# A change to a kernel

A Trainium2 kernel in raw Bass. Each change is traced through the code before it is run; then its result is given, and at the end why.

## The inputs

From the reference program:

~~~python
kernel_name = 'mk_adaln_d1_jaxref_r8_401119'
_drawn_inputs = setup_inputs
def setup_inputs(seed: int=0):
    np.random.seed(seed)
    _w = jnp.asarray
    def _L0_attn_setup():
        import jax, jax.numpy as jnp
        import numpy as np
        B, SQ, H = (2, 256, 256)
        NH = 16
        HN = H // NH
        key = jax.random.key(seed)
        ks = jax.random.split(key, 6)
        query = jax.random.normal(ks[0], (B, SQ, H), dtype=jnp.float32)
        k_in = jax.random.normal(ks[1], (B, SQ, H), dtype=jnp.float32)
        v_in = jax.random.normal(ks[2], (B, SQ, H), dtype=jnp.float32)
        Wqkv = jax.random.normal(ks[3], (3 * H, H), dtype=jnp.float32) * (1.0 / np.sqrt(H))
        Wproj = jax.random.normal(ks[4], (H, H), dtype=jnp.float32) * (1.0 / np.sqrt(H))
        bproj = jnp.zeros((H,), dtype=jnp.float32)
        return {'query': query, 'key': k_in, 'value': v_in, 'Wqkv': Wqkv, 'Wproj': Wproj, 'bproj': bproj}
    _L0_attn_in = _L0_attn_setup()
    def _L0_ffn_setup():
        import jax, jax.numpy as jnp
        import numpy as np
        TOP_K = 2
        key = jax.random.key(seed)
        ks = jax.random.split(key, 4)
        G, S, F, E, H = (4, 256, 256, 8, 256)
        return {'x': jax.random.normal(ks[0], (G, S, F), dtype=jnp.float32), 'router_logits': jax.random.normal(ks[1], (F, E), dtype=jnp.float32) * 0.02, 'gating_einsum': jax.random.normal(ks[2], (E, 2, H, F), dtype=jnp.float32) * 0.02, 'linear': jax.random.normal(ks[3], (E, H, F), dtype=jnp.float32) * 0.02, 'per_expert_scale': jnp.ones((E,), dtype=jnp.float32), 'router_scale': jnp.ones((F,), dtype=jnp.float32)}
    _L0_ffn_in = _L0_ffn_setup()
    _L0_c = _w((lambda *s: np.random.randn(*s).astype(np.float32) * 0.05)(4, 256))
    _L0_wmod = _w((lambda *s: np.random.randn(*s).astype(np.float32) * 0.05)(256, 6 * 256) * 256 ** (-0.5))
    _d = {'L0_attn_query': _L0_attn_in['query'], 'L0_attn_key': _L0_attn_in['key'], 'L0_attn_value': _L0_attn_in['value'], 'L0_attn_Wqkv': _L0_attn_in['Wqkv'], 'L0_attn_Wproj': _L0_attn_in['Wproj'], 'L0_attn_bproj': _L0_attn_in['bproj'], 'L0_ffn_router_logits': _L0_ffn_in['router_logits'], 'L0_ffn_gating_einsum': _L0_ffn_in['gating_einsum'], 'L0_ffn_linear': _L0_ffn_in['linear'], 'L0_ffn_per_expert_scale': _L0_ffn_in['per_expert_scale'], 'L0_ffn_router_scale': _L0_ffn_in['router_scale'], 'L0_c': _L0_c, 'L0_wmod': _L0_wmod}
    _x0 = _d['L0_attn_query']
    _d['L0_attn_query'] = jax.random.normal(jax.random.fold_in(jax.random.key(seed), 1), (4, 512, 256), dtype=_x0.dtype)
    del _x0
    return _d
def setup_inputs(seed=0):
    import zlib
    import numpy as np
    out = dict(_drawn_inputs(seed))
    spreads = {'L0_attn_bproj': (0.0, 0.326),
     'L0_ffn_per_expert_scale': (1.0, 0.6),
     'L0_ffn_router_scale': (1.0, 0.6)}
    factors = {'L0_ffn_router_logits': 8.0, 'L0_ffn_gating_einsum': 8.0, 'L0_ffn_linear': 8.0}
    for name, (base, spread) in spreads.items():
        noise = np.random.default_rng([zlib.crc32(name.encode()), seed]).standard_normal(out[name].shape)
        drawn = base * np.exp(spread * noise) if base else spread * noise
        out[name] = jnp.asarray(drawn.astype(out[name].dtype))
    for name, factor in factors.items():
        out[name] = (out[name] * factor).astype(out[name].dtype)
    return out
~~~

## The kernel

This version passes the check below. Parts that the changes do not touch are left out, as marked.

~~~python
from contextlib import ExitStack
import concourse.bass as bass
from concourse import mybir
F32 = mybir.dt.float32
BF16 = mybir.dt.bfloat16
U32 = mybir.dt.uint32
I32 = mybir.dt.int32
ACT = mybir.ActivationFunctionType
ALU = mybir.AluOpType
AX = mybir.AxisListType.X
P = 128
B, SQ, H = 4, 512, 256
NH, HN = 16, 16
TB = SQ // P
NT = B * TB
KC = H // P
NQ = B * NH // 4
PR = 6 * HN
MR = 3
E = 8
CAP = (B * SQ * 2 + E * (P - 1)) // P
SEG = B * SQ + P
FULL = B * SQ * 2 // P
DUMMY = E * SEG
ROWS = DUMMY + (CAP - FULL) * P
# ... lines 26 to 31 stand in the diff
    ctx = ExitStack()
    with ctx:
        def sb(name, shape, dt=F32):
            return ctx.enter_context(nc.sbuf_tensor(name, shape, dt))
        def sem(name):
            return ctx.enter_context(nc.semaphore(name))
        def dram(name, shape, dt=F32):
            return nc.dram_tensor(name, shape, dt, kind="Internal").ap()
        qk_d = dram("qk_d", [2, NQ, 3, 64, SQ], BF16)
        ctx_d = dram("ctx_d", [NQ, P, SQ])
        mod_d = dram("mod_d", [B, 6 * H])
        slots_d = dram("slots_d", [ROWS, H])
        made_d = dram("made_d", [CAP * P, H])
        ident = sb("ident", [P, P])
        minus_half = sb("minus_half", [P, 16])
        identb = sb("identb", [P, P], BF16)
        x_sb = sb("x_sb", [P, NT, H])
        w_T = sb("w_T", [P, KC, 3 * H])
        wp_T = sb("wp_T", [P, KC, H])
        lin = sb("lin", [P, E, KC, H])
# ... lines 52 to 61 left out
        mod_b = sb("mod_b", [P, 4, B, H])
        mod_flat = mod_b[:, :, :, :].rearrange("p r b n -> p (r b n)")
        bp_b = sb("bp_b", [P, H])
# ... lines 65 to 73 left out
        wp_g = space[:, 0:8 * H].rearrange("p (b k n) -> p b k n", b=B, k=KC)
        rest = sb("rest", [P, 2, SQ])
# ... lines 76 to 83 left out
        probs = sb("probs", [P, 2, 4 * SQ])
        gate_raw = probs[:, :, :].rearrange("p n x -> p (n x)").rearrange("p (e c f) -> p e c f", e=4, c=4)
        h2 = qst[:, :, :].rearrange("p n x -> p (n x)").bitcast(F32).rearrange("p (n h) -> p n h", n=NT)
# ... lines 87 to 94 stand in the diff
        xsT = late[:, 7 * H:9 * H].rearrange("p (n k x) -> p n k x", n=2, k=KC)
        gelu = late[:, 9 * H:11 * H].rearrange("p (n h) -> p n h", n=2)
        acts = late[:, 11 * H:13 * H].rearrange("p (n h) -> p n h", n=2)
# ... lines 98 to 101 left out
        def small(*shape, dt=F32):
            n = 1
            for d in shape:
                n *= d
            v = area[:, taken[0]:taken[0] + n]
            taken[0] += n
            assert taken[0] <= 8 * H
            v = v if dt == F32 else v.bitcast(dt)
            if len(shape) == 2:
                v = v.rearrange("p (a b) -> p a b", a=shape[0])
# ... lines 112 to 132 stand in the diff
        zeros = sb("zeros", [P, H])
        tab = sb("tab", [1, 2, 40 * E])
        m_rows = sb("m_rows", [P, E * 16])
# ... lines 136 to 142 stand in the diff
        r_scale = sb("r_scale", [P, KC])
        e_scale = sb("e_scale", [P, E])
        ps = ctx.enter_context(nc.psum_tensor("ps", [P, 8, 512], F32))
# ... lines 146 to 149 left out
        bp_loaded = sem("bp_loaded")
        pool_step = sem("pool_step")
# ... lines 152 to 163 left out
        modb_loaded = sem("modb_loaded")
# ... lines 165 to 167 left out
        xn_ready = sem("xn_ready")
# ... lines 169 to 174 left out
        lo_ready = sem("lo_ready")
        qk_stored = [sem(f"qk_stored{n}") for n in range(4)]
# ... lines 177 to 181 left out
        s_reduced = sem("s_reduced")
        split1, split2, split3, m_split = (sem(n) for n in ("split1", "split2", "split3", "m_split"))
        m_turned = sem("m_turned")
        m_evac = sem("m_evac")
        st_ready = sem("st_ready")
        exp_done = sem("exp_done")
        v_staged = sem("v_staged")
# ... lines 189 to 195 stand in the diff
        xb_ready = sem("xb_ready")
        out_stored = sem("out_stored")
# ... lines 198 to 202 left out
        rw_ready = sem("rw_ready")
        const_ready = sem("const_ready")
        wpg_ready = sem("wpg_ready")
        var2_ready, var2_eps, rstd2_ready, nbias2_ready = (sem(n) for n in ("var2_ready", "var2_eps", "rstd2_ready", "nbias2_ready"))
        normed2 = sem("normed2")
        h2_ready = sem("h2_ready")
        ssq_ready, ssq_eps, rrms_ready = (sem(n) for n in ("ssq_ready", "ssq_eps", "rrms_ready"))
        h2_turned, h2T_ready, logit_done, logit_read = (sem(n) for n in ("h2_turned", "h2T_ready", "logit_done", "logit_read"))
        d_ready, e_ready = sem("d_ready"), sem("e_ready")
        chosen_ready, counted, slot_ready = sem("chosen_ready"), sem("counted"), sem("slot_ready")
# ... lines 213 to 222 left out
        squared = sem("squared")
        rows_ready = sem("rows_ready")
        block = ctx.enter_context(nc.Block())
        S_BANK, ST_BANK, PV_BANK, M_BANK = 0, 4, 6, 7
# ... lines 227 to 229 left out
        def _(sp):
# ... lines 231 to 297 left out
            def quad(it, u, more):
                i = 4 * it + u
                if more or u < 3:
                    sp.wait_ge(m_evac, i + 2)
                    load_mrow((u + 1) % 4, (u + 1) % 2)
                if more:
                    sp.wait_ge(st_ready, 16 * i + 16)
                    load_stack(i + 4, u)
                sp.wait_ge(ctx_evac, ONE + i + 1)
                dst = ctx_d[i] if isinstance(i, int) else ctx_d[bass.ds(i, 1)]
                sp.dma_start(dst, ctx_o[:, u % 2, :]).then_inc(ctx_stored[u % 2], 16)
# ... lines 309 to 324 stand in the diff
                sp.dma_start(slots_d[bass.ds(row, P), :], zeros[:, :]).then_inc(pad_stored, 16)
            sp.wait_ge(pad_stored, 16 * (E + CAP - FULL))
            sp.wait_ge(sent, 16 * 2 * NT)
# ... lines 328 to 346 left out
            for n in range(NT):
                sp.wait_ge(out_ready, n + 1)
                sp.dma_start(out_v[n], x_sb[:, n, :]).then_inc(out_stored, 16)
            sp.wait_ge(out_stored, 16 * NT)
        @block.gpsimd
        def _(pool):
            pool.memset(minus_half[:, :], -0.5)
            pool.memset(ident[:, :], 0.0).then_inc(pool_step, 1)
            pool.wait_ge(pool_step, 1)
            pool.affine_select(out=ident[:, :], in_=ident[:, :], compare_op=ALU.not_equal, fill=1.0,
                               base=0, pattern=[[-1, P]], channel_multiplier=1).then_inc(ident_ready, 1)
            pool.wait_ge(ident_ready, 1)
            pool.tensor_copy(identb[:, :], ident[:, :]).then_inc(ident_ready, 1)
            def inverse_deviation(b):
                pool.wait_ge(var_ready, b + 1)
                pool.tensor_scalar(rstd[:, :], mv[:, :, 1], EPS_LN, None, ALU.add).then_inc(var_eps, 1)
                pool.wait_ge(var_eps, b + 1)
                pool.tensor_tensor(rstd[:, :], rstd[:, :], minus_half[:, 0:TB], ALU.pow).then_inc(rstd_ready, 1)
# ... lines 365 to 376 left out
            pool.memset(after_0[:, :], 1.0)
            pool.memset(earlier[:, :], 1.0).then_inc(const_ready, 1)
            pool.wait_ge(const_ready, 1)
# ... lines 380 to 386 stand in the diff
            pool.iota(m_rows[:, :], pattern=[[0, E], [P, 16]], base=0, channel_multiplier=0,
                      allow_small_or_imprecise_dtypes=True).then_inc(const_ready, 1)
            pool.wait_ge(const_ready, 3)
            pool.iota(tab[:, 0, :], pattern=[[1, 40], [0, E]], base=0, channel_multiplier=0,
                      allow_small_or_imprecise_dtypes=True)
            pool.iota(tab[:, 1, :], pattern=[[0, 40], [1, E]], base=0, channel_multiplier=0,
                      allow_small_or_imprecise_dtypes=True).then_inc(const_ready, 1)
# ... lines 394 to 398 left out
            for n in range(4 * B):
# ... lines 400 to 402 left out
                pool.tensor_scalar(pieces[:, n % 4, 1, :], rest[:, n % 2, :], 1.0, None, ALU.mult)\
                    .then_inc(mid_ready, 1)
            def stage_v(i, par2):
                pool.wait_ge(v_init, 2)
                pool.tensor_copy(v_st[:, par2, :], v_all[:, bass.ds(i, 1), :, :].rearrange("p o t c -> p (o t c)"))\
                    .then_inc(v_staged, 1)
            def split_max(j, par2):
                pc = mpc[:, par2, 0:48].rearrange("p (s n) -> p s n", s=MR)
                pool.tensor_tensor(pc[:, 0, :], negm[:, par2, :], ones[:, 0:16], ALU.mult).then_inc(split1, 1)
                pool.wait_ge(split1, j + 1)
                pool.tensor_tensor(mrest[:, par2, :], negm[:, par2, :], pc[:, 0, :], ALU.subtract).then_inc(split2, 1)
                pool.wait_ge(split2, j + 1)
                pool.tensor_tensor(pc[:, 1, :], mrest[:, par2, :], ones[:, 0:16], ALU.mult).then_inc(split3, 1)
                pool.wait_ge(split3, j + 1)
# ... lines 417 to 422 stand in the diff
            def quad(it, u, more):
                i = 4 * it + u
                if more or u < 3:
                    if not more:
                        pool.wait_ge(pv_done, 4 * i)
                    stage_v(i + 1, (u + 1) % 2)
                if more or u < 2:
                    pool.wait_ge(s_reduced, 8 * (i + 3))
                    pool.wait_ge(m_turned, i + 1)
                    split_max(i + 2, u % 2)
# ... lines 433 to 464 stand in the diff
            pool.wait_ge(rows_ready, 1)
            for n in range(2):
                pool.wait_ge(made_stored[n], ONE + 16 * (CAP // 2 + (CAP % 2 if n == 0 else 0)))
# ... lines 468 to 475 left out
        def _(act):
# ... lines 477 to 488 left out
            def evac_hT(b):
# ... lines 490 to 492 left out
                for k in range(KC):
                    last = act.activation(hT[:, b % 2, k, :], ps[:, k, :], ACT.Identity,
                                          bias=modT[:, SA * KC + k, b:b + 1], scale=modT[:, CA * KC + k, b:b + 1])
# ... lines 496 to 533 left out
            def quad(it, u, more):
                i = 4 * it + u
                for k in range(4):
                    if k < 3:
                        exps(i, k + 1)
                    elif more or u < 3:
                        exps(i + 1, 0)
                    if k == 0 and (more or u < 3):
                        evac_m(i + 1, (u + 1) % 2)
                act.wait_ge(ctx_stored[u % 2], ONE + 16 * (2 * it + u // 2))
                evac_ctx(i, u % 2)
            with act.Fori(0, 3) as it:
                for u in range(4):
# ... lines 547 to 582 stand in the diff
            def do_gelu(t, u):
                act.wait_ge(gate_done, t + 1)
                act.activation(gelu[:, u, :], ps[:, 2 + u, 0:H], ACT.Gelu_apprx_tanh).then_inc(gelu_ready, 1)
            def take_made(t, u, before):
                act.wait_ge(down_done, t + 1)
                act.wait_ge(made_stored[u], ONE + 16 * before)
                act.activation(made[:, u, :], ps[:, 4, 0:H], ACT.Copy).then_inc(made_ready, 1)
# ... lines 590 to 599 left out
        def _(dve):
            chain = [0]
            def link(ins):
                chain[0] += 1
                ins.then_inc(dve_chain, 1)
                dve.wait_ge(dve_chain, chain[0])
# ... lines 606 to 655 left out
            def reduce(j, pair, par2):
                dve.wait_ge(s_ready, 8 * j + pair + 1)
                bank = S_BANK + 2 * (pair % 2)
# ... lines 659 to 663 left out
            def quad(it, u):
                j = 4 * it + u + 2
                dve.wait_ge(m_split, j - 1)
                for pair in range(8):
                    reduce(j, pair, u % 2)
            with dve.Fori(0, 3) as it:
                for u in range(4):
# ... lines 671 to 747 stand in the diff
            link(dve.tensor_tensor(fits, over(filled[:, :], 16), m_rows[:, :].rearrange("p (e m) -> p e m", e=E), ALU.is_gt))
            link(dve.reduce_sum(filled[:, :], fits, AX))
            link(dve.tensor_tensor_scan(ends[:, :], ones[:, 0:E], filled[:, :], 0.0, ALU.mult, ALU.add))
            link(dve.tensor_tensor(firsts[:, :], ends[:, :], filled[:, :], ALU.subtract))
            tau, number, mine, use, row = (v.rearrange("o (t e) -> o t e", e=E)
# ... lines 753 to 761 left out
            link(dve.scalar_tensor_tensor(row, all_tiles(shift), -spare, mine, ALU.add, ALU.mult))
            dve.reduce_sum(tab_f[:, 0:40], row, AX)
            link(dve.reduce_sum(tab_f[:, 40:80], use, AX))
# ... lines 765 to 777 stand in the diff
            def do_acts(t, u):
# ... lines 779 to 785 stand in the diff
                    take_actsT(t)
# ... lines 787 to 796 left out
        def _(pe):
# ... lines 798 to 901 left out
            def quad(it, u, more):
                i = 4 * it + u
                ahead = more or u < 2
                if ahead:
                    pe.wait_ge(stack_loaded[(u + 2) % 4], 96 * (it + 1 + (u + 2) // 4))
                for k in range(4):
                    here = k < 3
                    nxt = here or more or u < 3
                    if not here and nxt:
                        pe.wait_ge(mrow_loaded[(u + 1) % 4], 16 * (it + 1 + (u + 1) // 4))
                    args = (i, k + 1, u) if here else (i + 1, 0, (u + 1) % 4)
                    if ahead:
                        s_tile(i + 2, 4 * k, (u + 2) % 4)
                        s_tile(i + 2, 4 * k + 1, (u + 2) % 4)
                    if nxt:
                        st_tile(*args[0:2], 0, args[2])
                        st_tile(*args[0:2], 1, args[2])
                    if k == 0:
                        pe.wait_ge(v_staged, i + 1)
                        pe.wait_ge(ctx_evac, ONE + i)
                    pv(i, k, u % 2)
                    if nxt:
                        st_tile(*args[0:2], 2, args[2])
                        st_tile(*args[0:2], 3, args[2])
                    if ahead:
                        s_tile(i + 2, 4 * k + 2, (u + 2) % 4)
                        s_tile(i + 2, 4 * k + 3, (u + 2) % 4)
                    if k == 0 and (more or u < 3):
                        pe.wait_ge(m_evac, i + 1)
                        turn_m(i + 1, (u + 1) % 2)
            with pe.Fori(0, 3) as it:
                for u in range(4):
# ... lines 934 to 988 stand in the diff
                    last = pe.transpose(ps[:, 0, k * P:(k + 1) * P], xs[:, u, k * P:(k + 1) * P], ident[:, :])
# ... lines 990 to 1039 left out
    for i, (shape, dtype) in enumerate(_OUTS):
# ... lines 1041 to 1046 left out
~~~

## The check

Each version is built for the chip and then run in the instruction-level simulator with its race detector on. The run must end, and the outputs must be finite and agree with the reference within bounds. A version can fail by a data race, a semaphore race, a deadlock, NaN or inf, wrong values, a read of memory that it has not written, or a refusal by the build. The simulator fills memory that was never written with NaN and refuses most reads of bytes that still belong to an earlier tile.

## Change 1, to the kernel above

~~~diff
--- before.py
+++ after.py
@@ -26,6 +26,8 @@
 ONE = 1
 BIG = 32768.0
 EPS_LN, EPS_RMS = 1e-5, 1e-6
+NG = 2
+GT = NT // NG
 SA, CA, GA, SB, CB, GB = range(6)
 def adaln_block(nc, query, w_qkv, w_proj, b_proj, router_w, gating, linear,
                 expert_scale, router_scale, cond, w_mod, out):
@@ -87,8 +89,11 @@
         ctx_o = area[:, 4 * H:8 * H].rearrange("p (n x) -> p n x", n=2)
         v_flat = v_all[:, :, :, :].rearrange("p q t c -> p (q t c)")
         ctx_n = v_flat[:, 0:KC * B * SQ].rearrange("p (k b x) -> p k b x", k=KC, b=B)
-        sums = v_flat[:, KC * B * SQ:2 * KC * B * SQ].rearrange("p (k b x) -> p k b x", k=KC, b=B)
+        sums_0 = v_flat[:, KC * B * SQ:(KC + 1) * B * SQ].rearrange("p (b x) -> p b x", b=B)
+        ranks = v_flat[:, (KC + 1) * B * SQ:(KC + 1) * B * SQ + 2 * GT * E * E].rearrange(
+            "p (n t a b) -> p n t a b", n=2, t=GT, a=E)
         late = kst[:, :, :].rearrange("p n x -> p (n x)").bitcast(F32)
+        sums_1 = late[:, 0:B * SQ].rearrange("p (b x) -> p b x", b=B)
         h2T = late[:, 0:4 * H].rearrange("p (n k x) -> p n k x", n=4, k=KC)
         squares = late[:, 4 * H:5 * H]
         xs = late[:, 5 * H:7 * H].rearrange("p (n h) -> p n h", n=2)
@@ -112,21 +117,21 @@
             if len(shape) == 3:
                 v = v.rearrange("p (a b c) -> p a b c", a=shape[0], b=shape[1])
             return v
-        st2, mv2 = small(TB, 6), small(TB, 2)
-        rstd2, nbias2 = small(TB), small(TB)
+        st2, mv2 = small(NT, 6), small(NT, 2)
+        rstd2, nbias2 = small(NT), small(NT)
         ssq, rrms = small(NT), small(NT)
-        logit, prob, chosen = small(TB, E), small(TB, E), small(TB, E)
-        top, total, guard = small(TB), small(TB), small(TB)
-        above, equal = small(TB, E, E), small(TB, E, E)
-        count, totals, upto, place = small(TB, E), small(E, TB), small(E, TB), small(TB, E)
-        mark, hit = small(TB, E), small(TB, E)
-        start = small(E)
-        hits = small(2, NT, E)
+        logit, prob, chosen = small(NT, E), small(NT, E), small(NT, E)
+        top, total, picked = small(NT), small(NT), small(NT)
+        count, totals, upto, place = small(GT, E), small(E, GT), small(E, GT), small(GT, E)
+        before = small(E, GT)
+        start = before[:, :, 0]
+        marks, hits = small(2, NT, E), small(2, NT, E)
         slot_b = small(2, NT, dt=U32)
         slot_f, slot_w = small(2, NT), small(2, NT)
         slot_i = small(2, NT, dt=U32)
+        above, equal = ranks[:, 0], ranks[:, 1]
         earlier = sb("earlier", [P, E * E])
-        after_0 = sb("after_0", [P, E * TB])
+        after_0 = sb("after_0", [P, E * GT])
         minus_geq = sb("minus_geq", [P, P])
         ones = sb("ones", [P, P])
         seg_0 = sb("seg_0", [P, E])
@@ -136,7 +141,7 @@
         work = v_flat[0:1, 0:3 * 40 * E].rearrange("o (a b) -> o a b", a=3)
         ends, firsts, filled, shift = (sb(n, [P, E]) for n in ("ends", "firsts", "filled", "shift"))
         tab_f = sb("tab_f", [1, 2 * 40])
-        row_shift = sb("row_shift", [P, NT])
+        row_shift = sb("row_shift", [P, 2, NT])
         tab_i = sb("tab_i", [1, 2 * 40], I32)
         run_i = sb("run_i", [1, E], I32)
         r_w = sb("r_w", [P, KC, E])
@@ -189,7 +194,8 @@
         pv_done = sem("pv_done")
         ctx_evac = sem("ctx_evac")
         ctx_stored = [sem(f"ctx_stored{n}") for n in range(2)]
-        ctx_loaded = [sem(f"ctx_loaded{n}") for n in range(B)]
+        ctx_loaded = [sem(f"ctx_loaded{k}") for k in range(KC)]
+        half_ready = sem("half_ready")
         ctx_ready = sem("ctx_ready")
         proj_done = sem("proj_done")
         x1_ready = sem("x1_ready")
@@ -309,16 +315,33 @@
             with sp.Fori(0, 3) as it:
                 for u in range(4):
                     quad(it, u, True)
-            for u in range(4):
+            def load_ctx(kc, first, n, sum_rows):
+                p0 = (first - 8 * kc) * HN
+                for b in range(B):
+                    src = ctx_d[first:first + n, 32 * b:32 * b + HN, :]
+                    sp.dma_start(ctx_n[p0:p0 + n * HN, kc, b, :], src).then_inc(ctx_loaded[kc], 16)
+                    src = ctx_d[first:first + n, 32 * b + HN:32 * b + 2 * HN, :]
+                    sp.dma_start(sum_rows[p0:p0 + n * HN, b, :], src).then_inc(ctx_loaded[kc], 16)
+            def load_ctx_quad(i):
+                p0 = (i - 8) * HN
+                src = ctx_d[i].rearrange("(b s r) x -> s r b x", b=B, s=2)
+                sp.dma_start(ctx_n[p0:p0 + HN, 1, :, :], src[0]).then_inc(ctx_loaded[1], 16)
+                sp.dma_start(sums_1[p0:p0 + HN, :, :], src[1]).then_inc(ctx_loaded[1], 16)
+            def stored(n):
+                for slot in range(2):
+                    sp.wait_ge(ctx_stored[slot], ONE + 16 * ((n + 1 - slot) // 2))
+            quad(3, 0, False)
+            stored(8)
+            sp.wait_ge(v_staged, 12)
+            load_ctx(0, 0, 8, sums_0)
+            quad(3, 1, False)
+            sp.wait_ge(st_ready, 16 * 14)
+            stored(14)
+            load_ctx(1, 8, 6, sums_1)
+            for u in (2, 3):
                 quad(3, u, False)
-            for n in range(2):
-                sp.wait_ge(ctx_stored[n], ONE + 16 * NQ // 2)
-            for b in range(B):
-                for kc in range(KC):
-                    src = ctx_d[8 * kc:8 * kc + 8, 32 * b:32 * b + HN, :]
-                    sp.dma_start(ctx_n[:, kc, b, :], src).then_inc(ctx_loaded[b], 16)
-                    src = ctx_d[8 * kc:8 * kc + 8, 32 * b + HN:32 * b + HN + 1, :].to_broadcast([8, HN, SQ])
-                    sp.dma_start(sums[:, kc, b, :], src).then_inc(ctx_loaded[b], 16)
+                stored(13 + u)
+                load_ctx_quad(12 + u)
             sp.wait_ge(tab_ready, 1)
             for e in range(E):
                 row = sp.value_load(run_i[0:1, e:e + 1], min_val=e * SEG, max_val=e * SEG + B * SQ)
@@ -380,7 +403,7 @@
             pool.affine_select(out=minus_geq[:, :], in_=minus_geq[:, :], compare_op=ALU.is_ge, fill=0.0,
                                base=0, pattern=[[-1, P]], channel_multiplier=1)
             pool.affine_select(out=after_0[:, :], in_=after_0[:, :], compare_op=ALU.is_gt, fill=0.0,
-                               base=0, pattern=[[0, E], [1, TB]], channel_multiplier=0)
+                               base=0, pattern=[[0, E], [1, GT]], channel_multiplier=0)
             pool.affine_select(out=earlier[:, :], in_=earlier[:, :], compare_op=ALU.is_gt, fill=0.0,
                                base=0, pattern=[[1, E], [-1, E]], channel_multiplier=0).then_inc(const_ready, 1)
             pool.wait_ge(const_ready, 2)
@@ -417,6 +440,17 @@
                 pool.tensor_tensor(pc[:, 2, :], mrest[:, par2, :], pc[:, 1, :], ALU.subtract).then_inc(m_split, 1)
             pool.wait_ge(v_evac, 2 * B)
             stage_v(0, 0)
+            pool.wait_ge(modb_loaded, 64)
+            pool.wait_ge(bp_loaded, 16)
+            pool.wait_ge(xn_ready, B)
+            pool.wait_ge(lo_ready, 4 * B)
+            for b in range(B):
+                pool.tensor_tensor(rest[:, 0, 0:H], mod_b[:, 0, b, :], bp_b[:, :], ALU.mult).then_inc(pool_step, 1)
+                pool.wait_ge(pool_step, 2 + b)
+                x_rows = x_sb[:, b * TB:(b + 1) * TB, :]
+                pool.tensor_tensor(x_rows, x_rows, rest[:, 0, 0:H].unsqueeze(1).to_broadcast([P, TB, H]), ALU.add)\
+                    .then_inc(xb_ready, 1)
+                pool.wait_ge(xb_ready, b + 1)
             for j in range(2):
                 pool.wait_ge(s_reduced, 8 * (j + 1))
                 split_max(j, j)
@@ -433,32 +467,35 @@
             with pool.Fori(0, 3) as it:
                 for u in range(4):
                     quad(it, u, True)
-            pool.wait_ge(modb_loaded, 64)
-            pool.wait_ge(bp_loaded, 16)
-            pool.wait_ge(xn_ready, B)
+            for m in range(4):
+                pool.wait_ge(qk_stored[m], 32 * B)
             for u in range(4):
                 quad(3, u, False)
-                pool.tensor_tensor(rest[:, 0, 0:H], mod_b[:, 0, u, :], bp_b[:, :], ALU.mult).then_inc(pool_step, 1)
-                pool.wait_ge(pool_step, 2 + u)
-                for t in range(TB):
-                    last = pool.tensor_tensor(x_sb[:, u * TB + t, :], x_sb[:, u * TB + t, :], rest[:, 0, 0:H], ALU.add)
-                last.then_inc(xb_ready, 1)
-                pool.wait_ge(xb_ready, u + 1)
-                for k in range(KC):
-                    last = pool.tensor_tensor(wp_g[:, u, k, :], wp_T[:, k, :], mod_b[:, 0, u, :], ALU.mult)
-                last.then_inc(wpg_ready, 1)
-                pool.wait_ge(wpg_ready, u + 1)
-            def power(out_, in_, scale, eps, added, ready, b):
+                if u < 2:
+                    for b in range(2 * u, 2 * u + 2):
+                        last = pool.tensor_tensor(wp_g[:, b], wp_T[:, :, :], mod_b[:, 0, b, :].unsqueeze(1).to_broadcast([P, KC, H]), ALU.mult)
+                    last.then_inc(wpg_ready, 1)
+                if u == 2:
+                    pool.wait_ge(ctx_loaded[0], 16 * 2 * B)
+                    for b in range(B):
+                        last = pool.tensor_tensor(ctx_n[:, 0, b, :], ctx_n[:, 0, b, :], sums_0[:, b, :], ALU.divide)
+                    last.then_inc(half_ready, 1)
+            pool.wait_ge(ctx_loaded[1], 16 * (2 * B + 4))
+            for b in range(B):
+                pool.tensor_tensor(ctx_n[:, 1, b, :], ctx_n[:, 1, b, :], sums_1[:, b, :], ALU.divide).then_inc(ctx_ready, 1)
+            def power(out_, in_, scale, eps, added, ready, n):
                 pool.tensor_scalar(out_, in_, scale, eps, ALU.mult, ALU.add).then_inc(added, 1)
-                pool.wait_ge(added, b + 1)
-                pool.tensor_tensor(out_, out_, minus_half[:, 0:TB], ALU.pow).then_inc(ready, 1)
+                pool.wait_ge(added, n)
+                pool.tensor_tensor(out_, out_, minus_half[:, 0:out_.shape[1]], ALU.pow).then_inc(ready, 1)
             for b in range(B):
                 pool.wait_ge(var2_ready, b + 1)
-                power(rstd2, mv2[:, :, 1], 1.0, EPS_LN, var2_eps, rstd2_ready, b)
-                pool.wait_ge(ssq_ready, b + 1)
-                power(rrms[:, b * TB:(b + 1) * TB], ssq[:, b * TB:(b + 1) * TB], 1.0 / H, EPS_RMS, ssq_eps, rrms_ready, b)
-                pool.wait_ge(slot_ready, b + 1)
-                for n in range(b * TB, (b + 1) * TB):
+                power(rstd2[:, b * TB:(b + 1) * TB], mv2[:, b * TB:(b + 1) * TB, 1], 1.0, EPS_LN, var2_eps, rstd2_ready, b + 1)
+            for g in range(NG):
+                if g == NG - 1:
+                    pool.wait_ge(squared, NT)
+                    power(rrms, ssq, 1.0 / H, EPS_RMS, ssq_eps, rrms_ready, 1)
+                pool.wait_ge(slot_ready, g + 1)
+                for n in range(g * GT, (g + 1) * GT):
                     for c in range(2):
                         pool.indirect_dma_start(out=slots_d, out_offset=bass.IndirectOffsetOnAxis(ap=slot_i[:, c, n:n + 1], axis=0),
                                                 in_=h2[:, n, :], in_offset=None).then_inc(sent, 16)
@@ -547,36 +584,43 @@
                     quad(it, u, True)
             for u in range(4):
                 quad(3, u, False)
-            def x1_out(b):
+            def x1_out(pair):
+                act.wait_ge(proj_done, pair + 1)
+                act.activation(x_sb[:, 2 * pair:2 * pair + 2, :], ps[:, pair % 4, :].rearrange("p (n h) -> p n h", n=2),
+                               ACT.Copy).then_inc(x1_ready, 1)
+            def normalise(b):
+                act.wait_ge(nbias2_ready, b + 1)
                 for n in range(b * TB, (b + 1) * TB):
-                    act.wait_ge(proj_done, n + 1)
-                    act.activation(x_sb[:, n, :], ps[:, n % 2, 0:H], ACT.Copy).then_inc(x1_ready, 1)
-            x1_out(0)
-            for b in range(B):
-                act.wait_ge(nbias2_ready, b + 1)
-                for t in range(TB):
-                    last = act.activation(h2[:, b * TB + t, :], x_sb[:, b * TB + t, :], ACT.Identity,
-                                          bias=nbias2[:, t:t + 1], scale=rstd2[:, t:t + 1])
+                    last = act.activation(h2[:, n, :], x_sb[:, n, :], ACT.Identity,
+                                          bias=nbias2[:, n:n + 1], scale=rstd2[:, n:n + 1])
                 last.then_inc(normed2, 1)
-                if b + 1 < B:
-                    x1_out(b + 1)
-                act.wait_ge(h2_ready, b + 1)
-                for t in range(TB):
-                    n = b * TB + t
-                    if n:
-                        act.wait_ge(squared, n)
-                    act.activation(squares, h2[:, n, :], ACT.Square, accum_out=ssq[:, n:n + 1]).then_inc(squared, 1)
-                act.wait_ge(squared, TB * (b + 1))
-                act.activation(guard[:, 0:1], ssq[:, b * TB:b * TB + 1], ACT.Copy).then_inc(ssq_ready, 1)
-                for t in range(TB):
-                    n = b * TB + t
+            def take_h2T(b):
+                for n in range(b * TB, (b + 1) * TB):
                     act.wait_ge(h2_turned, n + 1)
                     if n >= 4:
                         act.wait_ge(logit_done, n - 3)
-                    act.activation(h2T[:, n % 4, :, :], ps[:, 2 + n % 2, 0:H].rearrange("p (k x) -> p k x", k=KC),
+                    act.activation(h2T[:, n % 4, :, :], ps[:, 4 + n % 2, 0:H].rearrange("p (k x) -> p k x", k=KC),
                                    ACT.Copy).then_inc(h2T_ready, 1)
-                act.wait_ge(d_ready, b + 1)
-                act.activation(prob[:, :, :], logit[:, :, :], ACT.Exp).then_inc(e_ready, 1)
+            for pair in range(4):
+                x1_out(pair)
+            normalise(0)
+            normalise(1)
+            x1_out(4)
+            x1_out(5)
+            take_h2T(0)
+            x1_out(6)
+            x1_out(7)
+            normalise(2)
+            take_h2T(1)
+            normalise(3)
+            take_h2T(2)
+            take_h2T(3)
+            for n in range(NT):
+                if n:
+                    act.wait_ge(squared, n)
+                act.activation(squares, h2[:, n, :], ACT.Square, accum_out=ssq[:, n:n + 1]).then_inc(squared, 1)
+            act.wait_ge(d_ready, 1)
+            act.activation(prob[:, :, :], prob[:, :, :], ACT.Exp).then_inc(e_ready, 1)
             def take_xsT(t, u):
                 act.wait_ge(xs_turned, t + 1)
                 act.activation(xsT[:, u, :, :], ps[:, 0, 0:H].rearrange("p (k x) -> p k x", k=KC), ACT.Copy).then_inc(xsT_ready, 1)
@@ -671,77 +715,75 @@
                     quad(it, u)
             for u in range(2):
                 quad(3, u)
-            for b in range(B):
-                dve.wait_ge(ctx_loaded[b], 64)
-                link(dve.reciprocal(sums[:, :, b, :], sums[:, :, b, :]))
-                dve.tensor_tensor(ctx_n[:, :, b, :], ctx_n[:, :, b, :], sums[:, :, b, :], ALU.mult)\
-                   .then_inc(ctx_ready, 1)
             def over(v, n):
                 return v.unsqueeze(2).to_broadcast([P, v.shape[1], n])
             dve.wait_ge(const_ready, 4)
-            link(dve.tensor_copy(start, seg_0[:, :]))
-            for b in range(B):
+            def statistics(b):
+                for n in range(b * TB, (b + 1) * TB):
+                    dve.wait_ge(x1_ready, n // 2 + 1)
+                    last = dve.bn_stats(st2[:, n, :], x_sb[:, n, :])
+                link(last)
+                for n in range(b * TB, (b + 1) * TB):
+                    last = dve.bn_aggr(mv2[:, n, :], st2[:, n, :])
+                last.then_inc(var2_ready, 1)
+            def norm_bias(b):
                 tiles = slice(b * TB, (b + 1) * TB)
-                for t in range(TB):
-                    dve.wait_ge(x1_ready, b * TB + t + 1)
-                    last = dve.bn_stats(st2[:, t, :], x_sb[:, b * TB + t, :])
-                link(last)
-                for t in range(TB):
-                    last = dve.bn_aggr(mv2[:, t, :], st2[:, t, :])
-                last.then_inc(var2_ready, 1)
                 dve.wait_ge(rstd2_ready, b + 1)
-                dve.scalar_tensor_tensor(nbias2, mv2[:, :, 0], -1.0, rstd2, ALU.mult, ALU.mult).then_inc(nbias2_ready, 1)
+                dve.scalar_tensor_tensor(nbias2[:, tiles], mv2[:, tiles, 0], -1.0, rstd2[:, tiles], ALU.mult, ALU.mult)\
+                    .then_inc(nbias2_ready, 1)
+            def modulate(b):
+                rows = h2[:, b * TB:(b + 1) * TB, :]
                 dve.wait_ge(normed2, b + 1)
-                link(dve.tensor_tensor(h2[:, tiles, :], h2[:, tiles, :], mod_b[:, 2, b, :].unsqueeze(1).to_broadcast([P, TB, H]), ALU.mult))
-                dve.tensor_tensor(h2[:, tiles, :], h2[:, tiles, :], mod_b[:, 1, b, :].unsqueeze(1).to_broadcast([P, TB, H]), ALU.add)\
-                   .then_inc(h2_ready, 1)
-                dve.wait_ge(logit_done, TB * (b + 1))
-                dve.wait_ge(rrms_ready, b + 1)
-                ins = dve.tensor_tensor(logit, ps[:, 4 + b % 2, 0:TB * E].rearrange("p (t e) -> p t e", t=TB),
-                                        over(rrms[:, tiles], E), ALU.mult)
-                link(ins)
-                one = logit.unsqueeze(3).to_broadcast([P, TB, E, E])
-                other = logit.unsqueeze(2).to_broadcast([P, TB, E, E])
-                dve.tensor_tensor(above, other, one, ALU.is_gt)
+                link(dve.tensor_tensor(rows, rows, mod_b[:, 2, b, :].unsqueeze(1).to_broadcast([P, TB, H]), ALU.mult))
+                dve.tensor_tensor(rows, rows, mod_b[:, 1, b, :].unsqueeze(1).to_broadcast([P, TB, H]), ALU.add)\
+                    .then_inc(h2_ready, 1)
+            def route(g):
+                tiles = slice(g * GT, (g + 1) * GT)
+                mine = chosen[:, tiles, :]
+                dve.wait_ge(logit_done, GT * (g + 1))
+                link(dve.tensor_copy(logit[:, tiles, :], ps[:, 6, g * GT * E:(g + 1) * GT * E].rearrange("p (t e) -> p t e", t=GT)))
+                one = logit[:, tiles, :].unsqueeze(3).to_broadcast([P, GT, E, E])
+                other = logit[:, tiles, :].unsqueeze(2).to_broadcast([P, GT, E, E])
                 dve.tensor_tensor(equal, other, one, ALU.is_equal)
-                link(dve.reduce_max(top, logit, AX))
-                dve.tensor_tensor(equal, equal, earlier[:, :].rearrange("p (a b) -> p a b", a=E).unsqueeze(1).to_broadcast([P, TB, E, E]), ALU.mult)
-                link(dve.tensor_tensor(logit, logit, over(top, E), ALU.subtract))
-                dve.sem_inc(d_ready, 1) if False else None
-                dve.tensor_tensor(above, above, equal, ALU.add).then_inc(d_ready, 1)
-                dve.wait_ge(d_ready, b + 1)
+                link(dve.tensor_tensor(above, other, one, ALU.is_gt))
+                link(dve.tensor_tensor(equal, equal, earlier[:, :].rearrange("p (a b) -> p a b", a=E).unsqueeze(1).to_broadcast([P, GT, E, E]), ALU.mult))
+                link(dve.tensor_tensor(above, above, equal, ALU.add))
                 link(dve.reduce_sum(count, above, AX))
-                dve.tensor_scalar(chosen, count, 2.0, None, ALU.is_lt).then_inc(chosen_ready, 1)
-                dve.wait_ge(e_ready, b + 1)
-                link(dve.reduce_sum(total, prob, AX))
-                link(dve.reciprocal(total, total))
-                link(dve.tensor_tensor(prob, prob, over(total, E), ALU.mult))
-                dve.wait_ge(chosen_ready, b + 1)
-                link(dve.tensor_tensor(prob, prob, chosen, ALU.mult))
-                link(dve.reduce_sum(total, prob, AX))
-                link(dve.tensor_scalar(guard, total, 0.0, None, ALU.is_le))
-                link(dve.tensor_tensor(total, total, guard, ALU.max))
-                link(dve.reciprocal(total, total))
-                link(dve.tensor_tensor(prob, prob, over(total, E), ALU.mult))
-                link(dve.tensor_tensor(prob, prob, e_scale[:, :].unsqueeze(1).to_broadcast([P, TB, E]), ALU.mult))
-                dve.wait_ge(counted, b + 1)
-                link(dve.tensor_copy(totals, ps[:, 7, 0:TB * E].rearrange("p (t e) -> p e t", t=TB)))
-                link(dve.tensor_tensor(totals[:, :, 0], totals[:, :, 0], start, ALU.add))
+                dve.tensor_scalar(mine, count, 2.0, None, ALU.is_lt).then_inc(chosen_ready, 1)
+                dve.wait_ge(chosen_ready, g + 1)
+                dve.wait_ge(counted, g + 1)
+                link(dve.tensor_tensor(totals, ps[:, 7, GT * E:2 * GT * E].rearrange("p (t e) -> p e t", t=GT), before, ALU.add))
                 link(dve.tensor_tensor_scan(upto.rearrange("p e t -> p (e t)"), after_0[:, :], totals.rearrange("p e t -> p (e t)"),
                                             0.0, ALU.mult, ALU.add))
-                dve.tensor_copy(start, upto[:, :, TB - 1])
-                link(dve.tensor_tensor(place, ps[:, 6, 0:TB * E].rearrange("p (t e) -> p t e", t=TB),
+                link(dve.tensor_tensor(place, ps[:, 7, 0:GT * E].rearrange("p (t e) -> p t e", t=GT),
                                        upto.rearrange("p e t -> p t e"), ALU.add))
-                for c, by, best in ((0, 1.0, ALU.max), (1, -BIG, ALU.min)):
-                    link(dve.scalar_tensor_tensor(mark, place, by, chosen, ALU.add, ALU.mult))
-                    link(dve.tensor_reduce(slot_f[:, c, tiles], mark, AX, best))
-                    dve.tensor_scalar(slot_i[:, c, tiles], slot_f[:, c, tiles], -by, None, ALU.add)
-                    link(dve.tensor_tensor(hit, mark, over(slot_f[:, c, tiles], E), ALU.is_equal))
-                    dve.tensor_copy(hits[:, c, tiles, :], hit)
-                    link(dve.tensor_tensor(hit, hit, prob, ALU.mult))
-                    last = dve.reduce_sum(slot_w[:, c, tiles], hit, AX)
-                    link(last) if c == 0 else last.then_inc(slot_ready, 1)
-                dve.wait_ge(slot_ready, b + 1)
+                ways = ((0, 1.0, ALU.max), (1, -BIG, ALU.min))
+                for c, by, _ in ways:
+                    last = dve.scalar_tensor_tensor(marks[:, c, tiles, :], place, by, mine, ALU.add, ALU.mult)
+                link(last)
+                for c, _, best in ways:
+                    last = dve.tensor_reduce(slot_f[:, c, tiles], marks[:, c, tiles, :], AX, best)
+                link(last)
+                for c, by, _ in ways:
+                    last = dve.tensor_scalar(slot_i[:, c, tiles], slot_f[:, c, tiles], -by, None, ALU.add)
+                last.then_inc(slot_ready, 1)
+                link(dve.tensor_copy(start, upto[:, :, GT - 1]))
+            link(dve.memset(before, 0.0))
+            link(dve.tensor_copy(start, seg_0[:, :]))
+            statistics(0)
+            statistics(1)
+            norm_bias(0)
+            norm_bias(1)
+            modulate(0)
+            statistics(2)
+            modulate(1)
+            norm_bias(2)
+            statistics(3)
+            norm_bias(3)
+            modulate(2)
+            route(0)
+            modulate(3)
+            route(1)
             dve.tensor_copy(run_i[:, :], start[0:1, :])
             link(dve.tensor_tensor(filled[:, :], start, seg_0[:, :], ALU.subtract))
             fits = above.rearrange("p t a b -> p (t a b)")[:, 0:E * 16].rearrange("p (e m) -> p e m", e=E)
@@ -765,13 +807,41 @@
             link(dve.scalar_tensor_tensor(tab_f[:, 0:40], tau[:, :, 0], float(P), tab_f[:, 0:40], ALU.mult, ALU.add))
             dve.tensor_scalar(tab_i[:, 0:40], tab_f[:, 0:40], spare, None, ALU.add)
             dve.tensor_copy(tab_i[:, 40:80], tab_f[:, 40:80]).then_inc(tab_ready, 1)
-            def rows_made():
-                for c, over_by in ((0, 1.0), (1, -BIG)):
-                    link(dve.tensor_tensor(hits[:, c], hits[:, c], shift[:, :].unsqueeze(1).to_broadcast([P, NT, E]), ALU.mult))
-                    link(dve.reduce_sum(row_shift[:, :], hits[:, c], AX))
-                    link(dve.tensor_tensor(slot_f[:, c, :], slot_f[:, c, :], row_shift[:, :], ALU.subtract))
-                    last = dve.tensor_scalar(slot_b[:, c, :], slot_f[:, c, :], -over_by, None, ALU.add)
-                last.then_inc(rows_ready, 1)
+            dve.wait_ge(rrms_ready, 1)
+            link(dve.tensor_tensor(prob, logit, over(rrms, E), ALU.mult))
+            link(dve.reduce_max(top, prob, AX))
+            dve.tensor_tensor(prob, prob, over(top, E), ALU.subtract).then_inc(d_ready, 1)
+            for c in range(2):
+                last = dve.tensor_tensor(hits[:, c], marks[:, c], over(slot_f[:, c, :], E), ALU.is_equal)
+            link(last)
+            for c in range(2):
+                last = dve.tensor_tensor(marks[:, c], hits[:, c], shift[:, :].unsqueeze(1).to_broadcast([P, NT, E]), ALU.mult)
+            link(last)
+            for c in range(2):
+                last = dve.reduce_sum(row_shift[:, c, :], marks[:, c], AX)
+            link(last)
+            link(dve.tensor_tensor(slot_f, slot_f, row_shift[:, :, :], ALU.subtract))
+            for c, by in ((0, 1.0), (1, -BIG)):
+                last = dve.tensor_scalar(slot_b[:, c, :], slot_f[:, c, :], -by, None, ALU.add)
+            last.then_inc(rows_ready, 1)
+            dve.wait_ge(e_ready, 1)
+            dve.reduce_sum(total, prob, AX)
+            link(dve.tensor_tensor(logit, prob, chosen, ALU.mult))
+            dve.reduce_sum(picked, logit, AX)
+            dve.tensor_tensor(prob, prob, e_scale[:, :].unsqueeze(1).to_broadcast([P, NT, E]), ALU.mult)
+            link(dve.reciprocal(total, total))
+            link(dve.tensor_tensor(picked, picked, total, ALU.mult))
+            link(dve.tensor_scalar(top, picked, 0.0, None, ALU.is_le))
+            link(dve.tensor_tensor(picked, picked, top, ALU.max))
+            link(dve.reciprocal(picked, picked))
+            link(dve.tensor_tensor(total, total, picked, ALU.mult))
+            for c in range(2):
+                last = dve.tensor_tensor(hits[:, c], hits[:, c], prob, ALU.mult)
+            link(last)
+            for c in range(2):
+                last = dve.reduce_sum(slot_w[:, c, :], hits[:, c], AX)
+            link(last)
+            link(dve.tensor_tensor(slot_w, slot_w, total.unsqueeze(1).to_broadcast([P, 2, NT]), ALU.mult))
             def take_actsT(t):
                 dve.wait_ge(acts_turned, t + 1)
                 dve.tensor_copy(actsT[:, :, :], ps[:, 1, 0:H].rearrange("p (k x) -> p k x", k=KC)).then_inc(actsT_ready, 1)
@@ -779,7 +849,6 @@
                 dve.wait_ge(gelu_ready, t + 1)
                 dve.tensor_tensor(acts[:, u, :], ps[:, 2 + u, H:2 * H], gelu[:, u, :], ALU.mult).then_inc(acts_ready, 1)
             do_acts(0, 0)
-            rows_made()
             with dve.Fori(0, CAP // 2) as it:
                 for u in range(2):
                     t = 2 * it + u
@@ -934,55 +1003,77 @@
                     quad(it, u, True)
             for u in range(4):
                 quad(3, u, False)
-            def project(b):
-                pe.wait_ge(ctx_ready, b + 1)
-                for t in range(TB):
-                    n = b * TB + t
-                    if n >= 2:
-                        pe.wait_ge(x1_ready, n - 1)
-                    for k in range(KC):
-                        pe.matmul(ps[:, n % 2, 0:H], ctx_n[:, k, b, t * P:(t + 1) * P], wp_g[:, b, k, :],
-                                  start=k == 0, stop=False)
-                    pe.matmul(ps[:, n % 2, 0:H], ident[:, :], x_sb[:, n, :], start=False, stop=True).then_inc(proj_done, 1)
-            pe.wait_ge(exp_done, 16 * NQ)
-            pe.wait_ge(s_reduced, 8 * NQ)
-            pe.wait_ge(m_evac, NQ)
-            pe.wait_ge(ctx_evac, ONE + NQ)
-            pe.wait_ge(xb_ready, B)
-            pe.wait_ge(wpg_ready, B)
-            pe.wait_ge(const_ready, 4)
-            pe.wait_ge(rw_ready, 1)
-            project(0)
-            for b in range(B):
-                if b + 1 < B:
-                    project(b + 1)
+            def project_half(pair):
+                bank = ps[:, pair % 4, :]
+                if pair >= 4:
+                    pe.wait_ge(x1_ready, pair - 3)
+                pe.matmul(bank, ident[:, :], x_sb[:, 2 * pair:2 * pair + 2, :].rearrange("p n h -> p (n h)"), start=True, stop=False)
+                project_slots(pair, 0)
+            def project_slots(pair, kc):
+                b = pair // 2
+                for n in range(2):
+                    t = 2 * (pair % 2) + n
+                    last = pe.matmul(ps[:, pair % 4, n * H:(n + 1) * H], ctx_n[:, kc, b, t * P:(t + 1) * P], wp_g[:, b, kc, :],
+                                     start=False, stop=kc == KC - 1)
+                if kc == KC - 1:
+                    last.then_inc(proj_done, 1)
+            def turn_h2(b):
                 pe.wait_ge(h2_ready, b + 1)
-                for t in range(TB):
-                    n = b * TB + t
+                for n in range(b * TB, (b + 1) * TB):
                     if n >= 2:
                         pe.wait_ge(h2T_ready, n - 1)
                     for k in range(KC):
-                        last = pe.transpose(ps[:, 2 + n % 2, k * P:(k + 1) * P], h2[:, n, k * P:(k + 1) * P], ident[:, :])
+                        last = pe.transpose(ps[:, 4 + n % 2, k * P:(k + 1) * P], h2[:, n, k * P:(k + 1) * P], ident[:, :])
                     last.then_inc(h2_turned, 1)
-                if b >= 2:
-                    pe.wait_ge(chosen_ready, b - 1)
-                for t in range(TB):
-                    n = b * TB + t
+            def logits(b):
+                for n in range(b * TB, (b + 1) * TB):
                     pe.wait_ge(h2T_ready, n + 1)
                     for k in range(KC):
-                        last = pe.matmul(ps[:, 4 + b % 2, t * E:(t + 1) * E], h2T[:, n % 4, k, :], r_w[:, k, :],
+                        last = pe.matmul(ps[:, 6, n * E:(n + 1) * E], h2T[:, n % 4, k, :], r_w[:, k, :],
                                          start=k == 0, stop=k == KC - 1)
                     last.then_inc(logit_done, 1)
-                pe.wait_ge(chosen_ready, b + 1)
-                if b >= 1:
-                    pe.wait_ge(slot_ready, b)
-                flat = chosen.rearrange("p t e -> p (t e)")
-                pe.matmul(ps[:, 6, 0:TB * E], minus_geq[:, :], flat, start=True, stop=True)
-                pe.matmul(ps[:, 7, 0:TB * E], ones[:, :], flat, start=True, stop=True).then_inc(counted, 1)
+            def counts(g):
+                pe.wait_ge(chosen_ready, g + 1)
+                if g >= 1:
+                    pe.wait_ge(slot_ready, g)
+                flat = chosen[:, g * GT:(g + 1) * GT, :].rearrange("p t e -> p (t e)")
+                pe.matmul(ps[:, 7, 0:GT * E], minus_geq[:, :], flat, start=True, stop=True)
+                pe.matmul(ps[:, 7, GT * E:2 * GT * E], ones[:, :], flat, start=True, stop=True).then_inc(counted, 1)
+            pe.wait_ge(s_reduced, 8 * NQ)
+            pe.wait_ge(xb_ready, B)
+            pe.wait_ge(wpg_ready, 2)
+            pe.wait_ge(half_ready, 1)
+            for pair in range(4):
+                project_half(pair)
+            for pair in range(4):
+                pe.wait_ge(ctx_ready, pair // 2 + 1)
+                project_slots(pair, 1)
+            pe.wait_ge(ctx_ready, B)
+            for pair in (4, 5):
+                project_half(pair)
+                project_slots(pair, 1)
+            pe.wait_ge(exp_done, 16 * NQ)
+            turn_h2(0)
+            for pair in (6, 7):
+                project_half(pair)
+                project_slots(pair, 1)
+            pe.wait_ge(ctx_evac, ONE + NQ)
+            pe.wait_ge(m_evac, NQ)
+            pe.wait_ge(const_ready, 4)
+            pe.wait_ge(rw_ready, 1)
+            logits(0)
+            turn_h2(1)
+            logits(1)
+            counts(0)
+            turn_h2(2)
+            logits(2)
+            turn_h2(3)
+            logits(3)
+            counts(1)
             def turn_slots(t, u, before):
                 pe.wait_ge(xs_loaded[u], 16 * (before + 1))
                 if isinstance(t, int) and t == 0:
-                    pe.wait_ge(x1_ready, NT)
+                    pe.wait_ge(x1_ready, NT // 2)
                 else:
                     pe.wait_ge(xsT_ready, t)
                 for k in range(KC):
~~~

### Trace

1. Hunks in order.
 - Constants NG=2, GT=8.
 - `sums` splits into `sums_0` (v_flat 4096:6144) and `sums_1` (late 0:2048). `ranks` takes v_flat 6144:7168.
 - The small views in `area` are resized; `before` is new and `start` is a column of it. `row_shift` becomes [P,2,NT].
 - `ctx_loaded` is now per kc; `half_ready` is new.
 - SP loads ctx in parts between the last quads.
 - Pool: `after_0` pattern; x_sb bias add moved before the splits; wp_g, divides and `power` rewritten.
 - ACT: x1 per pair, new order of normalise and take_h2T, squares and Exp at the end.
 - DVE: statistics, modulate, route, then the weights after `tab_ready`.
 - PE: projection into banks 0-3, transposes in 4/5, logits in 6, counts in 7.

2. Space. The sizes are 96+32+32+32=192, then 384 → 576, 48 → 624, 4×64 → 880, `before` → 944, marks and hits → 1456, slot_b, slot_f and slot_w → 1552, slot_i → 1584. The assert allows 2048. The initial `taken` is left out; from 0 this fits.

3. Do the early SP loads overwrite live v_all? The old `sums` ended at 8192, so v_all spans at least 16×512. ctx_n kc0 covers heads 0-3, kc1 heads 4-7, `sums_0` heads 8-11, `ranks` heads 12-13. `sp.wait_ge(v_staged, 12)` is met by `stage_v(11)`, so heads 0-11 are already copied. DVE writes `ranks` only after logits, long after the last staging. Safe.

4. h2 needs 4096 floats in qst and the printed views of late reach 3328 in kst, consistent with four slots of 2048 bf16, whose declaration is left out. `sums_1` is then slots 0 and 1, last used by i=12 and 13. The s tiles of 13 precede its st tiles on PE, whose matmuls complete in order. `st_ready >= 224` means the st tiles of i=13 have completed. Closed on that size.

5. Counts of stores and loads. `stored(8)` asks ONE+64 in both slots, `stored(14)` ONE+112, `stored(15)` ONE+128 and ONE+112, `stored(16)` ONE+128 each. Could a later store supply the count? ACT waits for the previous store of a slot before refilling it, so one store is in flight per slot. The Trainium skill page on DMA warns about two in flight on one semaphore; that does not arise. ctx_loaded[0] gets 8 DMAs and Pool waits 128. ctx_loaded[1] gets 8+2+2=12 and Pool waits 192. Partitions: 0-95 for heads 8-13, then 96 and 112 for 14 and 15; all 128 are covered. The rearrange `(b s r) x -> s r b x` matches rows 32b and 32b+16.

6. The sums now read all 16 rows 32b+16..32b+31 instead of one broadcast row. Their value depends on the filling of v_all, whose lines are left out. No printed line shows other than ones there. This stays as a residual.

7. Pool's earlier x_sb add. `rest` was last read for the lo pieces; `lo_ready >= 4B` covers that. `xn_ready >= B` covers the norm's reads. The next trip's write of `rest` waits `xb_ready b+1`. pool_step runs 1, then 2..5, matching 2+b. Does waiting for `modb_loaded` before the first split block SP? The loads' place in SP is left out; nothing printed shows them after an mrow load.

8. Pool tail. wp_g waits for all `qk_stored` at 32B, which is B visits of two DMAs each. `wpg_ready` reaches 2, as PE waits. At u=2 Pool waits on ctx_loaded[0], issued by SP after quad(3,0), which needs stores, `m_evac` 14 and the ctx evacuation of i=12; splits 14 and 15 are already done. No cycle. `half_ready` precedes PE's kc0 reads and `ctx_ready` b+1 its kc1 reads; pairs 0,1 wait 1, pairs 2,3 wait 2.

9. PSUM accumulation. The ident matmul writes 512 columns with start=True, then both halves add with start=False. Does an interleaved group clear another? Pairs 0-3 hold banks 0-3 separately, so no second start falls in an open bank. Pairs 4..7 wait x1_ready 1..4, matching evacuation of the same bank. Old score users are closed by `s_reduced >= 8*NQ`, banks 4/5 by exp_done, 6 by ctx_evac, 7 by m_evac.

10. Deadlock walk. ACT evacuates 0-3, normalises 0 and 1, evacuates 4 and 5, then takes h2T 0-3. PE has projected 4,5 and turned 0 after modulate(0). DVE statistics(2) needs x1_ready 6, available then. PE projects 6,7; ACT evacuates them before take_h2T(1), which needs logit_done 1..4 from logits(0). statistics(3) needs 8, met. modulate(2) needs normalise(2), which precedes take_h2T(1). route(0) needs logit_done 8; counts(0) needs chosen_ready 1. Then modulate(3) finds normed2 4, and the last batch follows. No cycle.

11. Bank conflicts in routing. DVE copies bank 6 and chosen_ready comes after it; PE sits at counts(0) until then, so logits(2) cannot collide. On the second trip PE writes only bank 7. Bank 7 is read twice under links before slot_ready 1, and counts(1) waits for it. h2T slot reuse waits logit_done n-3: n=4 waits 1, n=15 waits 12.

12. Routing values. `before` is zero except t=0, so totals equal counts plus start at t=0; `after_0` is 0 at t=0 and 1 later over 8 tiles, so the scan restarts per expert. upto at t=7 becomes the next start. Ranking raw logits is unchanged by the positive rrms factor. Each dependent DVE step has a link or a wait behind it, including picked, which the link on reciprocal(total) covers.

13. Is `before` written too early over ctx_o? It lies at 880:944, below 1024 where ctx_o starts, taking offset 0. marks cross 1024 but are written after ctx_ready, hence after all stores. The other tenant of area[:,0:4H] is left out.

14. Weights: exp·scale/total divided by max(picked/total, guard) equals the old product. Pool's rrms waits squared 16, and DVE waits rrms_ready before using it; ACT's squares need nothing from that point of DVE. slot_w now follows rows_ready; its consumer is left out, and if on DVE the final link closes it. MoE start: `x1_ready, NT // 2` is 8, the new total; bank 4 was drained by the end of logits(3).

15. Every printed suspicion closes. The riskiest new access is the load into `sums_1` over K stacks while heads 14 and 15 still run, closed by `sp.wait_ge(st_ready, 16 * 14)`. The forecast is a pass, with residual doubt on the unseen ones rows, the mod_b load position and the slot_w reader.

Verdict before the run: it passes the check (chance of passing: 77 in 100).

### Result

The version was refused by the build.

~~~text
AssertionError: tensor_tensor on nc.gpsimd: divide with in0 dt.float32, in1 dt.float32 and out dt.float32 has no Pool-engine datapath: with a floating-point out the Pool engine runs only pow, or add, subtract and mult on floating-point inputs (neuron-cc: NCC_IBIR766 "the Pool engine only supports pow/add/subtract/mult for float TensorTensor", or NCC_IXCG966 / NCC_IXCG083 when in0 is a 32- or 64-bit integer); use nc.vector.tensor_tensor
  line 1134, in kernel: adaln_block(nc, *args)
  line 374, in adaln_block: @block.gpsimd
  line 481, in _: last = pool.tensor_tensor(ctx_n[:, 0, b, :], ctx_n[:, 0, b, :], sums_0[:, b, :], ALU.divide)
~~~

## Why change 1 failed

Another version passed the same check. Against the failing version:

~~~diff
--- before.py
+++ after.py
@@ -46,6 +46,7 @@
         made_d = dram("made_d", [CAP * P, H])
         ident = sb("ident", [P, P])
         minus_half = sb("minus_half", [P, 16])
+        one_less = sb("one_less", [P, 1])
         identb = sb("identb", [P, P], BF16)
         x_sb = sb("x_sb", [P, NT, H])
         w_T = sb("w_T", [P, KC, 3 * H])
@@ -195,7 +196,7 @@
         ctx_evac = sem("ctx_evac")
         ctx_stored = [sem(f"ctx_stored{n}") for n in range(2)]
         ctx_loaded = [sem(f"ctx_loaded{k}") for k in range(KC)]
-        half_ready = sem("half_ready")
+        inverse_ready, half_ready = sem("inverse_ready"), sem("half_ready")
         ctx_ready = sem("ctx_ready")
         proj_done = sem("proj_done")
         x1_ready = sem("x1_ready")
@@ -374,6 +375,7 @@
         @block.gpsimd
         def _(pool):
             pool.memset(minus_half[:, :], -0.5)
+            pool.memset(one_less[:, :], -1.0)
             pool.memset(ident[:, :], 0.0).then_inc(pool_step, 1)
             pool.wait_ge(pool_step, 1)
             pool.affine_select(out=ident[:, :], in_=ident[:, :], compare_op=ALU.not_equal, fill=1.0,
@@ -429,6 +431,7 @@
                 pool.wait_ge(v_init, 2)
                 pool.tensor_copy(v_st[:, par2, :], v_all[:, bass.ds(i, 1), :, :].rearrange("p o t c -> p (o t c)"))\
                     .then_inc(v_staged, 1)
+            minus_one = one_less[:, :].to_broadcast([P, SQ])
             def split_max(j, par2):
                 pc = mpc[:, par2, 0:48].rearrange("p (s n) -> p s n", s=MR)
                 pool.tensor_tensor(pc[:, 0, :], negm[:, par2, :], ones[:, 0:16], ALU.mult).then_inc(split1, 1)
@@ -478,11 +481,10 @@
                 if u == 2:
                     pool.wait_ge(ctx_loaded[0], 16 * 2 * B)
                     for b in range(B):
-                        last = pool.tensor_tensor(ctx_n[:, 0, b, :], ctx_n[:, 0, b, :], sums_0[:, b, :], ALU.divide)
-                    last.then_inc(half_ready, 1)
+                        pool.tensor_tensor(sums_0[:, b, :], sums_0[:, b, :], minus_one, ALU.pow).then_inc(inverse_ready, 1)
             pool.wait_ge(ctx_loaded[1], 16 * (2 * B + 4))
             for b in range(B):
-                pool.tensor_tensor(ctx_n[:, 1, b, :], ctx_n[:, 1, b, :], sums_1[:, b, :], ALU.divide).then_inc(ctx_ready, 1)
+                pool.tensor_tensor(sums_1[:, b, :], sums_1[:, b, :], minus_one, ALU.pow).then_inc(inverse_ready, 1)
             def power(out_, in_, scale, eps, added, ready, n):
                 pool.tensor_scalar(out_, in_, scale, eps, ALU.mult, ALU.add).then_inc(added, 1)
                 pool.wait_ge(added, n)
@@ -768,6 +770,12 @@
                     last = dve.tensor_scalar(slot_i[:, c, tiles], slot_f[:, c, tiles], -by, None, ALU.add)
                 last.then_inc(slot_ready, 1)
                 link(dve.tensor_copy(start, upto[:, :, GT - 1]))
+            for b in range(B):
+                dve.wait_ge(inverse_ready, b + 1)
+                dve.tensor_tensor(ctx_n[:, 0, b, :], ctx_n[:, 0, b, :], sums_0[:, b, :], ALU.mult).then_inc(half_ready, 1)
+            for b in range(B):
+                dve.wait_ge(inverse_ready, B + b + 1)
+                dve.tensor_tensor(ctx_n[:, 1, b, :], ctx_n[:, 1, b, :], sums_1[:, b, :], ALU.mult).then_inc(ctx_ready, 1)
             link(dve.memset(before, 0.0))
             link(dve.tensor_copy(start, seg_0[:, :]))
             statistics(0)
@@ -1014,7 +1022,7 @@
                 for n in range(2):
                     t = 2 * (pair % 2) + n
                     last = pe.matmul(ps[:, pair % 4, n * H:(n + 1) * H], ctx_n[:, kc, b, t * P:(t + 1) * P], wp_g[:, b, kc, :],
-                                     start=False, stop=kc == KC - 1)
+                                     start=False, stop=kc == KC - 1 and n == 1)
                 if kc == KC - 1:
                     last.then_inc(proj_done, 1)
             def turn_h2(b):
@@ -1042,7 +1050,7 @@
             pe.wait_ge(s_reduced, 8 * NQ)
             pe.wait_ge(xb_ready, B)
             pe.wait_ge(wpg_ready, 2)
-            pe.wait_ge(half_ready, 1)
+            pe.wait_ge(half_ready, B)
             for pair in range(4):
                 project_half(pair)
             for pair in range(4):
~~~

The message states the rule: with a floating-point output the Pool engine runs only pow, add, subtract and mult on floating-point inputs. The change moved the softmax division from the Vector engine, which did `dve.reciprocal` and a multiply, to Pool, and wrote `pool.tensor_tensor(ctx_n[:, 0, b, :], ctx_n[:, 0, b, :], sums_0[:, b, :], ALU.divide)`. `ctx_n` and `sums_0` are float32, as the message confirms, so the builder's assertion fires while the Pool block is traced, at the kc 0 loop under `if u == 2`. The kc 1 line, `ctx_n[:, 1, b, :]` divided by `sums_1`, has the same form and would be refused likewise (not run).

The repair removes both divides. Pool raises the sums to the power -1.0 with `ALU.pow`, an operation that the message allows, and the Vector engine multiplies `ctx_n` by the result. `inverse_ready` orders the two engines, and `half_ready` now counts B multiplies, so PE waits for B. This cures the fault: the quotient is computed another way with legal instructions. The repair also makes `stop` true only for the second of the two kc 1 matmuls of a pair; the message says nothing of that line, and whether the old form would have failed is not run.

On a chip. The build refuses this version, so no program exists and nothing reaches a chip.

The trace in hindsight. Step 8 went wrong. It took up the Pool tail, named "wp_g, divides and `power`" from step 1, and checked only counts and order: ctx_loaded[0], `half_ready`, `ctx_ready`. That Pool can execute `ALU.divide` on float32 was assumed. The printed code held cause for doubt: the old kernel used `dve.reciprocal` and a multiply for these sums, Pool obtained inverse deviations through `ALU.pow` with `minus_half`, and every other printed Pool `tensor_tensor` uses mult, add, subtract or pow. That pattern suggests the limit; it does not prove it.

Step 9 read the accumulation group only for clearing by a second start. It passed over `stop=kc == KC - 1`, true on both column halves of one group that a single 512-column start had opened. The passing version lacks that form. Step 15 then ranked the load into `sums_1` as the riskiest access, although the new opcode on Pool had not been tested.

To carry over. When a change moves elementwise work to Pool, check each ALU operation against what Pool accepts for those dtypes before checking its semaphores: by this message, a floating-point `tensor_tensor` there may be only pow, add, subtract or mult.
